# A change to a kernel

A Trainium2 kernel in raw Bass. Each change is traced through the code before it is run; then its result is given, and at the end why.

## The inputs

From the reference program:

~~~python
kernel_name = 'mk_xattn_ffn_d2_seqx_r4_24dd04'
~~~

The reference program's inputs, by name, type and shape:

~~~text
x: float32 [16, 256, 256]
ctx_1024: float32 [16, 120, 256]
fside_BxSxS2_0: float32 [16, 256, 120]
mask_BxS2_bf1: bool [16, 120]
L0_xattn_Wq: float32 [1024, 256]
L0_xattn_Wkv: float32 [2048, 256]
L0_xattn_Wout: float32 [256, 1024]
L0_xattn_b_out: float32 [256]
L0_ffn_Wg: float32 [8, 256]
L0_ffn_W1: float32 [8, 512, 256]
L0_ffn_W2: float32 [8, 256, 512]
L0_ffn_W3: float32 [8, 512, 256]
L1_xattn_Wq: float32 [256, 256]
L1_xattn_bq: float32 [256]
L1_xattn_Wk: float32 [256, 256]
L1_xattn_bk: float32 [256]
L1_xattn_Wv: float32 [256, 256]
L1_xattn_bv: float32 [256]
L1_xattn_beta_risk: float32 []
L1_xattn_beta_prio: float32 []
L1_xattn_beta_impl: float32 []
L1_ffn_weight: float32 [256, 256]
L1_ffn_aux_weight1: float32 [256, 256]
L1_ffn_aux_weight2: float32 [256, 256]
L1_ffn_bias: float32 [256]
~~~

## The kernel

This version passes the check below. Parts that the changes do not touch are left out, as marked.

~~~python
import itertools
from collections import namedtuple
from contextlib import ExitStack
import concourse.bass as bass
from concourse import mybir
ALU = mybir.AluOpType
ACT = mybir.ActivationFunctionType
AX = mybir.AxisListType
F32 = mybir.dt.float32
F32R = mybir.dt.float32r
I32 = mybir.dt.int32
U32 = mybir.dt.uint32
# ... lines 13 to 15 left out
P = 128
B, S, D = 16, 256, 256
J = 120
H, DH = 16, 64
INNER = H * DH
TT = S // P
KD = D // P
MI = INNER // P
GROUPS = 4
HG = H // GROUPS
NT = B * TT
E, CAP, HID = 8, 512, 512
QT = CAP // P
# ... lines 29 to 48 left out
class Batch4:
# ... lines 50 to 55 left out
    def real(self):
        return not isinstance(self.n, int) or 0 <= self.n < B
    def at_least(self, n):
        return not isinstance(self.n, int) or self.n >= n
def pipeline(eng, body):
    for n in range(-1, 4):
        body(Batch(0, n))
    with eng.Fori(2, (B - 2) // 2) as i:
        for c in range(2):
# ... lines 65 to 71 stand in the diff
        def ps(name):
            return ctx.enter_context(nc.psum_tensor("ap_" + name, [P, 512], F32))
        def sem(name):
            return ctx.enter_context(nc.semaphore("a_" + name))
# ... lines 76 to 86 left out
        xres = [sb(f"xres{n}", [P, TT, D]) for n in range(2)]
# ... lines 88 to 90 left out
        mask8 = sb("mask8", [P, B * J], U8)
        bias = sb("bias", [P, B, J], BF16)
        xt = [sb(f"xt{n}", [P, KD, S]) for n in range(2)]
        xth = [sb(f"xth{n}", [P, KD, S], F32R) for n in range(2)]
        xtl = [sb(f"xtl{n}", [P, KD, S], F32R) for n in range(2)]
        qt = [sb(f"qt{n}", [P, MI, S]) for n in range(2)]
# ... lines 97 to 99 left out
        negmax = [sb(f"negmax{n}", [P, 2, TT * 2]) for n in range(2)]
        den = [sb(f"den{n}", [P, 2, TT * 2]) for n in range(2)]
        rden = [sb(f"rden{n}", [P, 2, TT * 2]) for n in range(2)]
        pt = [sb(f"pt{n}", [J, 2, 2, S]) for n in range(2)]
# ... lines 104 to 110 stand in the diff
        var = [sb(f"var{n}", [P, TT]) for n in range(2)]
        rstd_x = [sb(f"rstd_b{n}", [P, TT]) for n in range(2)]
        rstd_x1 = [sb(f"rstd_second{n}", [P, TT]) for n in range(2)]
        sim_ps = [ps("sim0"), ps("sim1")]
        t_ps = [ps("t0"), ps("t1")]
# ... lines 116 to 134 left out
        x1_done, xn1_done = sem("x1_done"), sem("xn1_done")
        kinds = ("v", "k", "q", "y", "x1t", "gate")
        made = {k: sem("made_" + k) for k in kinds}
        xres_ready = sem("xres_ready")
        out = {k: x1_done if k == "y" else sem("out_" + k) for k in kinds}
        xt_hi, xt_lo = sem("xt_hi"), sem("xt_lo")
        sim_done, biased, maxed, shifted = sem("sim_done"), sem("biased"), sem("maxed"), sem("shifted")
        exped, summed, inverted, normed = sem("exped"), sem("summed"), sem("inverted"), sem("normed")
        pt_made, pt_out = sem("pt_made"), sem("pt_out")
# ... lines 144 to 150 stand in the diff
        xn1_out = xn1_dram.rearrange("(b t p) c -> b p t c", p=P, t=TT)
        JOBS = ([[("k", 0, 2), ("k", 0, 3), ("q", 1, 0)],
                 [("q", 1, 1), ("q", 1, 2), ("x1t", -2, 0)],
                 [("y", -1, 0), ("v", 1, 0)],
                 [("q", 1, 3), ("v", 1, 1), ("gate", -2, 0)]],
                [[("q", 1, 0), ("q", 1, 1)],
                 [("q", 1, 2), ("q", 1, 3), ("x1t", -2, 0)],
                 [("y", -1, 0), ("k", 1, 0)],
                 [("k", 1, 1), ("v", 1, 0), ("v", 1, 1), ("gate", -2, 0)]])
        PARTS = {"v": 2, "k": 2, "q": 4, "y": 1, "x1t": 1, "gate": 1}
        flat = [(par, g, n) for par in range(2) for g in range(GROUPS) for n in range(len(JOBS[par][g]))]
# ... lines 162 to 167 left out
        def before_last(beta, g, n):
            for at in range(flat.index((beta.par, g, n)) - 2, -2 * len(flat), -2):
                par, g0, n0 = flat[at % len(flat)]
                kind, rel, part = JOBS[par][g0][n0]
                b = beta.shift(2 * (at // len(flat)) + par - beta.par + rel)
                if b.real() and not (kind == "y" and final(b)):
                    return kind, b, part
# ... lines 175 to 180 stand in the diff
            return isinstance(b.n, int) and b.n == B - 2
        def output_at(b, bank, t):
            return sim_ps[t][:, 0:D] if final(b) else bank[:, t * D:(t + 1) * D]
        def columns(name):
            n = int(name[1])
            return slice(512 * n, 512 * n + 512) if name[0] == "v" else slice(256 * n, 256 * n + 256)
# ... lines 187 to 198 left out
        def groups(beta, g):
            late = (beta.shift(-1), g + 2) if g < 2 else (beta, g - 2)
# ... lines 201 to 205 left out
        def _(sp):
# ... lines 207 to 216 left out
            def load_context(b):
                if b.at_least(2):
                    sp.wait_ge(ctx_lo, b.turn)
                sp.dma_start(ctxt[:, :, :, :], io["ctxp"][b.turn]).then_inc(ctx_in, 16)
            def load_piece(name):
                src = {"q": io["wqt"], "k": io["wkt"], "v": io["wvt"], "o": io["wot"]}[name[0]]
                src = src[:, 4 * int(name[1]):4 * int(name[1]) + 4, :] if name[0] == "o" else src[:, int(name[1])]
                if name[0] == "o":
                    sp.wait_ge(wv_lo, int(name[1]) + 1)
# ... lines 226 to 232 stand in the diff
                load_piece(name)
            load_context(Batch(0, 0))
            load_piece("k0")
# ... lines 236 to 240 left out
            sp.dma_start(mask8[:, :], io["mask"].rearrange("(a b) j -> a (b j)", a=1).to_broadcast([P, B * J])).then_inc(mask_in, 16)
# ... lines 242 to 244 left out
            sp.dma_start(bout[:, :], io["bout"].rearrange("(a c) -> a c", a=1).to_broadcast([P, D])).then_inc(small_in, 16)
            sp.dma_start(wgt[:, :, :], io["wgt"]).then_inc(small_in, 16)
            load_piece("o0")
            load_piece("o1")
            def block_of(beta):
                c = beta.shift(2)
                if c.real() and c.at_least(2):
                    load_x(c)
                    load_rows(c)
                    if c.par == 0:
# ... lines 255 to 261 stand in the diff
                if beta.shift(1).real():
                    load_residual(beta.shift(1))
# ... lines 264 to 270 stand in the diff
                (lh, ll), (rh, rl) = lhs, rhs
                nc.tensor.matmul(out_ap, lh, rh, start=start, stop=False)
                nc.tensor.matmul(out_ap, lh, rl, start=False, stop=False)
# ... lines 274 to 277 left out
            for n in range(4):
                pe.wait_ge(w_in[PIECES[n]], 16)
                for k in range(KD):
                    last = nc.tensor.matmul((t_ps + pv_ps)[n][:, 0:256], average[:, :],
                                            raw(PIECES[n])[:, k, :], start=k == 0, stop=k == KD - 1)
                last.then_inc(mean_made, 1)
            def output(b, bank, first, last_group, tiles=range(TT)):
                pe.wait_ge(o_hi, nth(b, last_group))
                pe.wait_ge(o_lo, nth(b, last_group))
                for t in tiles:
                    rows = slice(t * P, (t + 1) * P)
                    for m in range(2 * first, 2 * last_group):
                        last = mm3(output_at(b, bank, t), (oth[:, m, rows], otl[:, m, rows]),
                                   (wo[0][:, m, :], wo[1][:, m, :]), m == 0, m == MI - 1)
                return last
            def job(beta, g, n):
                kind, rel, part = JOBS[beta.par][g][n]
                b = beta.shift(rel)
                if not b.real():
# ... lines 297 to 303 stand in the diff
                if not b.at_least(1) and kind == "v":
                    pe.wait_ge(wv_lo, part + 1)
                if kind == "v":
                    if part == 0:
                        pe.wait_ge(ctx_lo, b.turn + 1)
                    for k in range(KD):
                        cols = slice(part * 512, part * 512 + 512)
                        last = mm3(bank[0:J, :], (ctxh[:, k, p, :], ctxl[:, k, p, :]),
                                   (wv[0][:, k, cols], wv[1][:, k, cols]), k == 0, k == KD - 1)
                elif kind == "k":
                    if part == 0:
                        pe.wait_ge(ctx_lo, b.turn + 1)
                    for m in range(2):
                        mi = 2 * part + m
                        cols = slice(mi * P, mi * P + P)
                        for k in range(KD):
                            last = mm3(bank[:, m * 2 * J:(m + 1) * 2 * J], (wk[0][:, k, cols], wk[1][:, k, cols]),
                                       (ctxh[:, k, :, :].rearrange("p a j -> p (a j)"), ctxl[:, k, :, :].rearrange("p a j -> p (a j)")),
                                       k == 0, k == KD - 1)
                elif kind == "q":
                    if part == 0:
                        pe.wait_ge(xt_lo, b.n + 1)
                    for m in range(2):
                        mi = 2 * part + m
                        cols = slice(mi * P, mi * P + P)
                        for k in range(KD):
                            last = mm3(bank[:, m * S:(m + 1) * S], (wq[0][:, k, cols], wq[1][:, k, cols]),
                                       (xth[p][:, k, :], xtl[p][:, k, :]), k == 0, k == KD - 1)
                elif kind == "y":
                    if not b.at_least(1):
# ... lines 334 to 351 stand in the diff
                last.then_inc(made[kind], 1)
            def sim(b, g):
                pe.wait_ge(out["k"], 2 * (b.n - b.par) + g + 1)
# ... lines 355 to 358 left out
                for t in range(TT):
                    for hh in range(2):
                        for odd in range(2):
                            m, rows = 2 * g + hh, slice(DH * odd, DH * odd + DH)
                            at = (t * 2 + hh) * J
                            last = nc.tensor.matmul(sim_ps[odd][:, at:at + J], qt[b.par][rows, m, t * P:(t + 1) * P],
                                                    kt[rows, m, b.par, :], start=True, stop=True)
# ... lines 366 to 380 left out
            def values(b, g):
# ... lines 382 to 389 left out
                for hh in range(2):
                    for odd in range(2):
                        h = HG * g + 2 * hh + odd
                        last = nc.tensor.matmul(pv_ps[g % 2][DH * odd:DH * odd + DH, hh * S:(hh + 1) * S],
                                                v[b.par][:, h * DH:h * DH + DH], pt[g % 2][:, odd, hh, :],
                                                start=True, stop=True)
                last.then_inc(pv_done, 1)
            def last_batch(beta, g):
                bank = job_bank(beta, 2, 0)
# ... lines 399 to 405 stand in the diff
                    values(beta.shift(-1), 3)
                elif g == 2:
                    sim(beta, 2)
                    output(beta.shift(-1), bank, 2, 3, range(1))
                    transposes(beta, 0)
                    output(beta.shift(-1), bank, 3, 4, range(1))
# ... lines 412 to 418 left out
            def block_of(beta):
                for g in range(GROUPS):
# ... lines 421 to 454 left out
        def _(act):
            def lead(name):
# ... lines 457 to 460 left out
                nc.scalar.copy(piece(name, 0), raw(name)).then_inc(w_hi, 1)
            def lead_x(b):
                act.wait_ge(xt_in[b.par], 16 * (b.turn + 1))
                if b.at_least(2):
                    act.wait_ge(made["q"], 4 * (b.n - 1))
                nc.scalar.copy(xth[b.par][:, :, :], xt[b.par][:, :, :]).then_inc(xt_hi, 1)
            def lead_context(b):
                act.wait_ge(ctx_in, 16 * (b.turn + 1))
                if b.at_least(2):
                    act.wait_ge(made["v"], 2 * b.n)
                    act.wait_ge(made["k"], 2 * b.n)
                nc.scalar.copy(ctxh[:, :, :, :], ctxt[:, :, :, :]).then_inc(ctx_hi, 1)
# ... lines 473 to 478 left out
            def job(beta, g, n):
                kind, rel, part = JOBS[beta.par][g][n]
                b = beta.shift(rel)
# ... lines 482 to 488 stand in the diff
                    nc.scalar.copy(v[p][:, part * 512:part * 512 + 512], bank[0:J, :]).then_inc(out["v"], 1)
                elif kind == "k":
                    if b.at_least(2):
                        act.wait_ge(sim_done, 2 * nth(b.shift(-1), part) + 2)
                    nc.scalar.copy(kt[:, 2 * part:2 * part + 2, :, :].rearrange("p a b j -> p (a b j)"),
                                   bank[:, 0:4 * J]).then_inc(out["k"], 1)
                elif kind == "q":
                    if part == 0 and b.at_least(2):
                        act.wait_ge(sim_done, 2 * nth(b.shift(-2), GROUPS))
                    nc.scalar.copy(qt[p][:, 2 * part:2 * part + 2, :].rearrange("p a b -> p (a b)"),
                                   bank[:, :]).then_inc(out["q"], 1)
# ... lines 500 to 506 stand in the diff
                    act.wait_ge(pt_made, 2 * n + odd + 1)
                    if odd == 0 and (b.at_least(1) or g >= 2):
                        act.wait_ge(pv_done, n - 1)
                    nc.scalar.copy(pt[g % 2][:, odd, :, :].rearrange("p a b -> p (a b)"),
                                   t_ps[odd][0:J, :]).then_inc(pt_out, 1)
# ... lines 512 to 518 stand in the diff
                n = nth(b, g)
                if g == 0 and odd == 0:
                    act.wait_ge(rstd_done[0], b.n + 1)
                act.wait_ge(shifted, 2 * n + odd + 1)
# ... lines 523 to 526 left out
            def block_of(beta):
                for g in range(GROUPS):
# ... lines 529 to 560 left out
        def _(pool):
            pool.memset(average[:, :], 1.0 / D).then_inc(consts_set, 1)
            pool.memset(neghalf[:, :], -0.5).then_inc(consts_set, 1)
            pool.memset(ident[:, :], 0.0).then_inc(consts_set, 1)
# ... lines 565 to 578 left out
            def shift(b, g):
                n = nth(b, g)
                for odd in range(2):
                    pool.wait_ge(maxed, 2 * n + odd + 1)
                    ap = prob[g % 4][:, odd, :, :]
                    nc.gpsimd.tensor_tensor(ap, ap, negmax[g % 2][:, odd, :].unsqueeze(2).to_broadcast([P, TT * 2, J]),
                                            ALU.add).then_inc(shifted, 1)
# ... lines 586 to 592 left out
            def add_output_bias(b):
# ... lines 594 to 596 left out
                nc.gpsimd.tensor_tensor(xres[b.par][:, :, :], xres[b.par][:, :, :],
                                        bout[:, :].unsqueeze(1).to_broadcast([P, TT, D]), ALU.add).then_inc(xres_ready, 1)
# ... lines 599 to 624 left out
        def _(dve):
            def lower(out_ap, whole, hi, signal):
                return nc.vector.tensor_tensor(out_ap, whole, hi.bitcast(F32), ALU.subtract).then_inc(signal, 1)
            def statistics(which, b, src):
# ... lines 629 to 637 left out
                if which == 0:
                    if b.at_least(1):
                        dve.wait_ge(rstd_done[0], b.n)
                    nc.vector.tensor_scalar(var[0][:, :], mv[0][:, :, 1], float(DH), DH * EPS, ALU.mult, ALU.add).then_inc(var_done[0], 1)
                else:
                    nc.vector.tensor_scalar(var[1][:, :], mv[1][:, :, 1], EPS, None, ALU.add).then_inc(var_done[1], 1)
# ... lines 644 to 664 left out
            for j in range(3):
                nc.vector.memset(steps[:, 15, j:j + 1], 2 * j + 2).then_inc(steps_set, 1)
            nc.vector.memset(steps[:, 16, :], 1).then_inc(steps_set, 1)
            nc.vector.memset(steps[:, 17, :], 0).then_inc(steps_set, 1)
            dve.wait_ge(steps_set, 5)
            nc.vector.tensor_scalar(steps[:, 14, :], steps[:, 15, :], 2, None, ALU.logical_shift_left).then_inc(steps_set, 1)
            dve.wait_ge(steps_set, 6)
            nc.vector.tensor_scalar(steps[:, 12:14, :], steps[:, 14:16, :], 4, None, ALU.logical_shift_left).then_inc(steps_set, 1)
            dve.wait_ge(steps_set, 7)
            nc.vector.tensor_scalar(steps[:, 8:12, :], steps[:, 12:16, :], 8, None, ALU.logical_shift_left).then_inc(steps_set, 1)
            dve.wait_ge(steps_set, 8)
            nc.vector.tensor_scalar(steps[:, 1:8, :], steps[:, 9:16, :], 16, None, ALU.logical_shift_left).then_inc(steps_set, 1)
# ... lines 677 to 693 left out
            nc.vector.tensor_scalar(bias[:, :, :].rearrange("p b j -> p (b j)"), mask8[:, :], -NEG, NEG,
                                    ALU.mult, ALU.add).then_inc(bias_set, 1)
# ... lines 696 to 698 left out
            def job(beta, g, n):
                kind, rel, part = JOBS[beta.par][g][n]
                b = beta.shift(rel)
                if not b.real() or kind not in ("y", "gate"):
# ... lines 703 to 721 stand in the diff
                    dve.wait_ge(rstd_done[1], b.n + 1)
                    for t in range(TT):
                        last = nc.vector.tensor_scalar(scores[:, :, bass.ds(TT * b.n + t, 1)].rearrange("p e t -> p (e t)"),
                                                       bank[:, t * E:(t + 1) * E], rstd_x1[p][:, t:t + 1], None, ALU.mult)
                    last.then_inc(out["gate"], 1)
            def add_bias(b, g):
# ... lines 728 to 730 left out
                for odd in range(2):
# ... lines 732 to 734 left out
                    nc.vector.tensor_tensor(prob[g % 4][:, odd, :, :], sim_ps[odd][:, 0:4 * J].rearrange("p (a j) -> p a j", j=J),
                                            bias[:, bass.ds(b.n, 1), :].to_broadcast([P, 4, J]), ALU.add).then_inc(biased, 1)
# ... lines 737 to 744 left out
            def sums(b, g):
# ... lines 746 to 749 left out
                nc.vector.tensor_reduce(den[g % 2][:, :, :], prob[g % 4][:, :, :, :], AX.X, ALU.add).then_inc(summed, 1)
# ... lines 751 to 757 left out
            def last_batch(beta, g):
# ... lines 759 to 767 left out
                else:
# ... lines 769 to 776 left out
                    dve.wait_ge(xn1_stored[beta.shift(-1).par], 16 * beta.shift(-1).turn)
            def block_of(beta):
                for g in range(GROUPS):
# ... lines 780 to 786 left out
                    before = (b.shift(-1), GROUPS - 1) if g == 0 else (b, g - 1)
# ... lines 788 to 813 left out
                        rest_x(beta.shift(2))
                    if g == 3 and d.real():
                        if d.at_least(2):
# ... lines 817 to 823 stand in the diff
    RING = 4
    ROUNDS = 17
    FIRST = float(NT * P // 2)
    with ExitStack() as ctx:
        def sb(name, shape, dt=F32):
            return ctx.enter_context(nc.sbuf_tensor("r_" + name, shape, dt))
        def ps(name):
            return ctx.enter_context(nc.psum_tensor("rp_" + name, [P, 512], F32))
        def sem(name):
            return ctx.enter_context(nc.semaphore("r_" + name))
        wide = [P, E, NT]
        both = [P, E, 2, NT]
        ones = sb("ones", [P, P], BF16)
        before = sb("before", [P, P], BF16)
# ... lines 838 to 854 left out
        gsum, count = sb("gsum", [P, E]), sb("count", [P, E])
# ... lines 856 to 898 left out
        ranked, onehot, gathered, found_set, spread, slots_set = late.ranked, late.onehot, late.gathered, late.found_set, late.spread, late.slots_set
        first_gathered = late.first_gathered
        folded, fold_read, bc_set = sem("folded"), sem("fold_read"), sem("bc_set")
# ... lines 902 to 908 stand in the diff
            names += [f"v{2 * i}", f"v{2 * i + 1}", f"k{i}", f"w{i}"]
        shares = [(name, n) for name in names for n in range(SHARES[name[0]])]
        ends = list(itertools.accumulate(THREES))
        FILL = [[(name, None) for name in (EARLY[n] if n < len(EARLY) else ())] + shares[ends[n] - THREES[n]:ends[n]] for n in range(len(THREES))]
        block = ctx.enter_context(nc.Block())
        @block.sync
        def _(sp):
            def load_context(i):
                if i >= 2:
                    sp.wait_ge(ctx_lo, i - 1)
                sp.dma_start(ctxt[i % 2][:, :, :, :], io["ctxp"][i]).then_inc(ctx_in[i % 2], 16)
            sp.dma_start(wq_n[:, :, :], io["wq1"]).then_inc(fold_in[0], 16)
            sp.dma_start(wk_n[:, :, :], io["wk1"]).then_inc(fold_in[0], 16)
            sp.dma_start(bq[:, :], io["bq"]).then_inc(small_in, 16)
            sp.dma_start(bk[:, :], io["bk"]).then_inc(small_in, 16)
            sp.dma_start(wv_t[:, :, :], io["wv1t"]).then_inc(wv_in, 16)
            load_context(0)
            sp.dma_start(w_t[:, :, :], io["ffwt"]).then_inc(fold_in[1], 16)
            sp.dma_start(a1_n[:, :, :], io["ffa1"]).then_inc(fold_in[1], 16)
            load_context(1)
            sp.dma_start(a2_n[:, :, :], io["ffa2"]).then_inc(a2_in, 16)
            for n in range(2):
                sp.dma_start(wraw[n][:, :, :], io["we"][n]).then_inc(expert_in, 16)
# ... lines 932 to 935 left out
        def _(pool):
            pool.memset(blocks[:, :], 1.0).then_inc(consts, 1)
            pool.wait_ge(consts, 1)
            pool.affine_select(out=blocks[:, :].rearrange("p (e t) -> p e t", e=E), in_=blocks[:, :].rearrange("p (e t) -> p e t", e=E),
                               compare_op=ALU.is_ge, fill=0.0, base=0, pattern=[[-16, E], [0, 16]], channel_multiplier=1).then_inc(consts, 1)
            pool.wait_ge(consts, 2)
            pool.affine_select(out=blocks[:, :].rearrange("p (e t) -> p e t", e=E), in_=blocks[:, :].rearrange("p (e t) -> p e t", e=E),
                               compare_op=ALU.is_ge, fill=0.0, base=15, pattern=[[16, E], [0, 16]], channel_multiplier=-1).then_inc(consts, 1)
# ... lines 944 to 961 left out
            pool.memset(before[:, :], -1.0).then_inc(consts, 1)
# ... lines 963 to 975 left out
            pool.memset(late.A[:, 3, :, :], 0.0).then_inc(consts, 1)
# ... lines 977 to 1012 left out
            beside(16)
            lower_context(6)
            beside(ROUNDS)
# ... lines 1016 to 1021 stand in the diff
                                        in_offset=bass.IndirectOffsetOnAxis(ap=slots[:, 0, q:q + 1], axis=0)).then_inc(first_gathered, 16)
        @block.tensor
        def _(pe):
# ... lines 1025 to 1097 left out
            def spread_peaks():
                pe.wait_ge(max_set, 1)
                nc.tensor.matmul(v_ps[1][:, 0:P], peak[:, 0:1].to_broadcast([P, P]), ident[:, :], start=True, stop=True).then_inc(max_all, 1)
            def fill(n):
                for name, part in FILL[n]:
                    if name == "peak":
                        spread_peaks()
                    elif name == "warm":
                        for _ in range(5):
                            nc.tensor.matmul(m_ps[:, 0:P], ident[:, :], ident[:, :], start=True, stop=True)
                    elif name[:7] == "columns":
                        fold_columns(int(name[7]))
                    elif name[:4] == "fold":
                        fold_squares(int(name[4]), [int(name[5])])
                    else:
                        {"k": second_keys, "w": second_bias, "v": second_values}[name[0]](int(name[1:]), part)
# ... lines 1114 to 1134 left out
            for n in range(ROUNDS):
                tally(n)
                fill(n)
            pe.wait_ge(limits_set, 1)
            nc.tensor.transpose(fold_ps[:, 0:P], limits[:, :].bitcast(F32), ident[:, :]).then_inc(limits_turned, 1)
            fill(ROUNDS)
# ... lines 1141 to 1144 left out
            nc.tensor.matmul(cnt_ps[0][:, :], before[:, :], split[:, :, :, :].rearrange("p e s t -> p (e s t)"),
                             start=True, stop=True).then_inc(counted, 1)
            fill(ROUNDS + 1)
            one_hots(0, fold_ps)
            pe.wait_ge(quarter_set, 5)
            pe.wait_ge(fold_read, 3)
# ... lines 1151 to 1157 stand in the diff
        @block.scalar
        def _(act):
            def lead(out_ap, whole):
                nc.scalar.copy(out_ap, whole).then_inc(weight_hi, 1)
            def lead_context(i):
# ... lines 1163 to 1167 left out
                nc.scalar.copy(ctxh[i % RING][:, :, :, :], ctxt[i % 2][:, :, :, :]).then_inc(ctx_hi, 1)
            def lead_expert(part):
                if part == 0:
                    act.wait_ge(expert_in, 32)
                e, w, cols = part // 4, part // 2 % 2, slice((part % 2) * HID, (part % 2 + 1) * HID)
                nc.scalar.copy(up_h[e][:, w, cols], wraw[e][:, w, cols]).then_inc(expert_hi, 1)
# ... lines 1174 to 1196 left out
            def read_values(b):
                act.wait_ge(v_made, b + 1)
                nc.scalar.copy(values[:, b, :], v_ps[b % 2][0:J, 0:D]).then_inc(v_read, 1)
            def read_ffn():
                act.wait_ge(folded, 4)
                nc.scalar.copy(ffn_w[:, :, :].rearrange("p a b -> p (a b)"), square_ps[2][:, :]).then_inc(fold_read, 1)
            def read(n):
                for name, part in FILL[n]:
                    if name == "fold21":
                        read_ffn()
                    elif part == SHARES.get(name[0], 0) - 1:
                        {"k": read_keys, "w": read_bias, "v": read_values}[name[0]](int(name[1:]))
            act.wait_ge(quarter_set, 1)
            for n in range(4):
                rows = slice(32 * n, 32 * n + 32)
                nc.scalar.copy(quarter[rows, 96:128], ident[rows, rows]).then_inc(quarter_set, 1)
# ... lines 1213 to 1220 left out
            nc.scalar.copy(bqb[:, :, :], bq[:, :].unsqueeze(2).to_broadcast([P, KD, P])).then_inc(bc_set, 1)
# ... lines 1222 to 1229 left out
            nc.scalar.copy(w2b[:, :, :], column_ps[:, 2:4].unsqueeze(2).to_broadcast([P, KD, P])).then_inc(bc_set, 1)
            nc.scalar.copy(u_mean[:, :], column_ps[:, 5:6]).then_inc(u_set, 1)
# ... lines 1232 to 1249 left out
            read(12)
            read(13)
            lead_context(5)
            read(14)
            lead_context(6)
            read(15)
            lead_context(7)
            read(16)
            lead_expert(4)
            read(17)
            act.wait_ge(grown_set, 1)
            nc.scalar.activation(grown[:, :, :], grown[:, :, :], ACT.Exp).then_inc(grown_set, 1)
            read(18)
            for part in (5, 6, 7):
                lead_expert(part)
            read(19)
        @block.vector
        def _(dve):
            V = nc.vector
            done = [0]
            def then(ins):
                done[0] += 1
# ... lines 1272 to 1288 left out
            V.tensor_tensor(cand[:, :], flipped[:, :].to_broadcast([P, 3]), steps[:, 1, :], ALU.bitwise_xor).then_inc(cand_set, 1)
            def two_bits(n, thresholds):
                t = slice(0, thresholds)
                reach(n, thresholds)
                V.tensor_tensor(pre[:, t], cand[:, t], flips[:, n, t], ALU.bitwise_xor).then_inc(pre_set, 1)
                if n == 2:
                    V.tensor_reduce(peak[:, :], turned[:, :], AX.X, ALU.max).then_inc(max_set, 1)
                if n == 6:
                    dve.wait_ge(max_all, 1)
                    V.tensor_reduce(expert_max[:, :], v_ps[1][:, 0:P].rearrange("p (e r) -> p e r", e=E), AX.X, ALU.max).then_inc(max_set, 1)
# ... lines 1299 to 1308 left out
            dve.wait_ge(cand_set, ROUNDS + 1)
# ... lines 1310 to 1315 left out
            V.tensor_tensor(split[:, :, 0, :], scores[:, :, :], least, ALU.is_gt).then_inc(split_set, 1)
            V.tensor_tensor(split[:, :, 1, :], scores[:, :, :], least, ALU.is_equal).then_inc(split_set, 1)
            flat = "p e s t -> p (e s t)"
            dve.wait_ge(consts, VALUES)
            dve.wait_ge(counted, ROUNDS + 1)
            then(V.tensor_tensor_scan(running[:, :, :, :].rearrange(flat), keep[:, :, :, :].rearrange(flat), cnt_ps[1][:, :],
                                      0.0, ALU.mult, ALU.add))
            dve.wait_ge(counted, ROUNDS + 2)
# ... lines 1324 to 1346 left out
            def read_slots(n, bank):
                lo, hi = OF[n]
                dve.wait_ge(spread, n + 1)
                V.tensor_scalar(slots[:, lo:hi, :], bank[:, 0:QT * (hi - lo)].rearrange("p (e q) -> p e q", q=QT), FIRST, None,
                                ALU.add).then_inc(slots_set, 1)
# ... lines 1352 to 1367 left out
            V.tensor_reduce(gsum[:, :], grown[:, :, :], AX.X, ALU.add).then_inc(grown_sum, 1)
# ... lines 1369 to 1383 left out
def second_layer(nc, io, ctx, x2_dram, out_dram, ident, second, small, sems, homes, banks, ended):
    _, keys_m, keys_bias, values, ffn_w, _ = second
    SC = D ** -0.5
    def sb(name, shape, dt=F32):
        return ctx.enter_context(nc.sbuf_tensor("l_" + name, shape, dt))
# ... lines 1389 to 1392 left out
    def sem(name):
        return sems[SECOND_SEMAPHORES.index(name)]
# ... lines 1395 to 1438 left out
    def second_sync(sp):
# ... lines 1440 to 1467 left out
        for n in range(2):
            sp.wait_ge(stored[n], 16 * (B // 2))
    def second_tensor(pe):
        def transposes(which, b):
# ... lines 1472 to 1477 left out
            rows = (x2, x3)[which][b.c % 4]
# ... lines 1479 to 1483 left out
        def scores(b):
# ... lines 1485 to 1530 left out
    def second_scalar(act):
# ... lines 1532 to 1538 left out
        def xt_copy(which, b):
# ... lines 1540 to 1542 left out
            nc.scalar.copy(xt[which][:, :, :].rearrange(flat), xt_ps[which][:, :]).then_inc(xt_out[which], 1)
# ... lines 1544 to 1551 left out
        def pt_copy(b):
# ... lines 1553 to 1555 left out
            nc.scalar.copy(pt[:, :], pt_ps[0:J, 0:S]).then_inc(pt_out, 1)
# ... lines 1557 to 1573 left out
    def second_gpsimd(pool):
# ... lines 1575 to 1577 left out
        def rsqrt(n):
            rows = slice(int(not n.real()), 1 + int(n.shift(-3).real()))
            pool.wait_ge(mv_done, n.n + 1)
            nc.gpsimd.tensor_tensor(var[:, rows, :], mv[n.c % 2][:, rows, :, 1], eps[:, rows, :], ALU.add).then_inc(var_done, 1)
            pool.wait_ge(var_done, n.n + 1)
            nc.gpsimd.tensor_tensor(rstd[n.c % 4][:, rows, :], var[:, rows, :], neghalf[:, rows, :], ALU.pow).then_inc(rstd_done, 1)
        def add_keys(b):
            pool.wait_ge(sided_a, b.n + 1)
            nc.gpsimd.tensor_tensor(sided[b.c % 2][:, :, :], sided[b.c % 2][:, :, :],
                                    keys_bias[:, bass.ds(b.n, 1), :].to_broadcast([P, TT, J]), ALU.add).then_inc(sided_b, 1)
# ... lines 1588 to 1682 left out
def experts_and_second_layer(nc, io, x1_dram, xn1_dram, out_dram, ident, expert_max, expert_inv, weights, slots, xg, second, small, late):
# ... lines 1684 to 1687 left out
    with ExitStack() as ctx:
        def sb(name, shape, dt=F32):
            return ctx.enter_context(nc.sbuf_tensor("e_" + name, shape, dt))
        def ps(name):
            return ctx.enter_context(nc.psum_tensor("ep_" + name, [P, 512], F32))
        def sem(name):
            return ctx.enter_context(nc.semaphore("e_" + name))
# ... lines 1695 to 1706 left out
        t_ps = [ps("t0"), ps("t1")]
# ... lines 1708 to 1732 left out
        def _(sp):
            sp.dma_start(wg[:, :, :].rearrange("p e c -> p (e c)"), io["wg"].rearrange("(a e) c -> a (e c)", a=1).to_broadcast([P, E * D])).then_inc(small_in, 16)
            sp.dma_start(betas[:, :], io["betas"].unsqueeze(0).to_broadcast([P, 3])).then_inc(second_small_in, 16)
            sp.dma_start(bias_w[:, :], io["ffb"].unsqueeze(0).to_broadcast([P, D])).then_inc(second_small_in, 16)
            sp.dma_start(value_bias[:, :], io["bv"].rearrange("(a c) -> a c", a=1).to_broadcast([J, D])).then_inc(second_small_in, 16)
            def load(i, c):
                sp.dma_start(wraw[c][:, :, :], io["we"][2 * i + c]).then_inc(w_in[c], 16)
# ... lines 1740 to 1745 left out
        def _(pool):
            def gather(i, c):
                e = 2 * i + c
                if e == 5:
                    pool.wait_ge(late.slots_set, 3)
                for q in range(QT):
                    pool.indirect_dma_start(out=xg[c][:, q, :], out_offset=None, in_=xn1_dram,
                                            in_offset=bass.IndirectOffsetOnAxis(ap=slots[:, e, q:q + 1], axis=0)).then_inc(x_in[c], 16)
            def scatter(e):
# ... lines 1755 to 1758 left out
                for q in range(QT):
# ... lines 1760 to 1763 left out
                    pool.indirect_dma_start(out=x1_dram, out_offset=bass.IndirectOffsetOnAxis(ap=slots[:, e, q:q + 1], axis=0),
                                            in_=y[c][:, q, :], in_offset=None, compute_op=ALU.add).then_inc(added[c], 16)
# ... lines 1766 to 1790 left out
        def _(pe):
# ... lines 1792 to 1796 left out
            def turn(i, c):
                e = 2 * i + c
                if isinstance(e, int) and e == 0:
                    pe.wait_ge(late.first_gathered, 16 * QT)
# ... lines 1801 to 1827 left out
            def down(e, c):
# ... lines 1829 to 1832 left out
                if isinstance(e, int) and e == 0:
                    pe.wait_ge(late.slots_set, 3)
                for q in range(QT):
                    if not (isinstance(e, int) and e == 0) and q % 2 == 0:
                        pe.wait_ge(y_done, 2 * e - 1 + q // 2)
                    for m in range(HT):
                        rows, cols = slice(q * P, (q + 1) * P), slice(m * D, (m + 1) * D)
# ... lines 1840 to 1844 left out
            def late_one_hots():
                pe.wait_ge(late.onehot, 3)
# ... lines 1847 to 1849 left out
                last.then_inc(late.gathered, 1)
            def late_spread():
                pe.wait_ge(late.found_set, 3)
# ... lines 1853 to 1855 left out
                last.then_inc(late.spread, 1)
# ... lines 1857 to 1890 left out
        def _(act):
            def leading(i, c):
                e = 2 * i + c
                for k in range(KD):
# ... lines 1895 to 1897 left out
                    nc.scalar.copy(xgh[:, k, :], t_ps[k][:, :]).then_inc(t_hi, 1)
# ... lines 1899 to 1913 left out
            def body(i, c):
                e = 2 * i + c
                there = not (isinstance(i, int) and i == E // 2 - 1 and c == 1)
                for m in range(HT):
# ... lines 1918 to 1923 left out
                    if m == 0:
                        nc.scalar.copy(down_h[c][:, :], wraw[c][:, 2, :]).then_inc(down_hi, 1)
                    if m in (1, 2) and there and not (isinstance(e, int) and e == 0):
                        if m == 1:
                            act.wait_ge(w_in[1 - c], 16 * (i + c))
                        nc.scalar.copy(up_h[1 - c][:, m - 1, :], wraw[1 - c][:, m - 1, :]).then_inc(up_hi, 1)
# ... lines 1930 to 1932 left out
                    nc.scalar.copy(hh[c][:, m, :], hid[m % 2][:, :]).then_inc(h_hi, 1)
# ... lines 1934 to 1948 left out
        def _(dve):
            V = nc.vector
            V.tensor_scalar(negmax[:, :], expert_max[:, :], -1.0, None, ALU.mult).then_inc(signs, 1)
            V.tensor_scalar(halfinv[:, :], expert_inv[:, :], 0.5, None, ALU.mult).then_inc(signs, 1)
            def score(i, c):
                e = 2 * i + c
                if isinstance(e, int) and e == 0:
                    dve.wait_ge(late.first_gathered, 16 * QT)
# ... lines 1957 to 1966 left out
            def rest(i, c):
                e = 2 * i + c
                for k in range(KD):
                    dve.wait_ge(t_hi, 2 * e + (k + 1))
                    V.tensor_tensor(xgl[:, k, :], t_ps[k][:, :], xgh[:, k, :].bitcast(F32), ALU.subtract).then_inc(t_lo, 1)
# ... lines 1972 to 1974 left out
            def late_own_blocks():
                dve.wait_ge(late.gathered, 3)
                V.tensor_tensor(late.found[:, :, :], y_ps[0][:, 0:48].rearrange("p (e b) -> p e b", e=3), late.own[:, 0:3, :],
                                ALU.mult).then_inc(late.found_set, 1)
            def late_slots():
                dve.wait_ge(late.spread, 3)
                V.tensor_scalar(slots[:, 5:, :], y_ps[1][:, 0:3 * QT].rearrange("p (e q) -> p e q", q=QT), float(NT * P // 2), None,
                                ALU.add).then_inc(late.slots_set, 1)
            rest(0, 0)
            def body(i, c):
# ... lines 1985 to 1991 left out
                for m in range(HT):
                    dve.wait_ge(tanh_done, HT * e + (m + 1))
                    V.scalar_tensor_tensor(out=hid[m % 2][:, :], in0=hid[m % 2][:, :], scalar=1.0, in1=u_ps[m % 2][:, :],
                                           op0=ALU.add, op1=ALU.mult).then_inc(gated_done, 1)
# ... lines 1996 to 2021 left out
            V.tensor_tensor(coef[:, :], betas[:, 0:1], betas[:, 1:2], ALU.add).then_inc(betas_added, 1)
# ... lines 2023 to 2032 left out
def layout(inputs):
# ... lines 2034 to 2036 left out
    ctx = a["ctx_1024"].transpose(0, 2, 1).reshape(B, KD, P, J).transpose(0, 2, 1, 3)
# ... lines 2038 to 2049 left out
def program(nc, io, out_dram):
    x1_dram = nc.dram_tensor("x1", [B * S, D], F32, kind="Internal").ap()
    xn1_dram = nc.dram_tensor("xn1", [B * S, D], F32, kind="Internal").ap()
    with ExitStack() as ctx:
        def sb(name, shape, dt=F32):
            return ctx.enter_context(nc.sbuf_tensor(name, shape, dt))
# ... lines 2056 to 2062 stand in the diff
                  sb("second_values", [J, B, D]), sb("second_ffn", [P, KD, D]), sb("second_value_bias", [J, D]))
        with ExitStack() as of_experts:
            def ring(name, shape, dt):
                return [of_experts.enter_context(nc.sbuf_tensor(f"{name}{n}", shape, dt)) for n in range(2)]
            weights = (ring("expert_raw", [P, 3, KD * HID], F32), ring("expert_up_hi", [P, 2, KD * HID], F32R),
                       ring("expert_up_lo", [P, 2, KD * HID], F32R), ring("expert_down_hi", [P, KD * HID], F32R),
                       ring("expert_down_lo", [P, KD * HID], F32R))
            slots = of_experts.enter_context(nc.sbuf_tensor("slots", [P, E, QT], U32))
            xg = ring("tokens", [P, QT, D], F32)
            def kept(name, shape, dt):
                return of_experts.enter_context(nc.sbuf_tensor("late_" + name, shape, dt))
            late = Late(kept("low", [P, E, NT], F16), kept("high", [P, E, NT], F16), kept("values_of", [P, 32, NT], F16),
# ... lines 2075 to 2081 stand in the diff
    import concourse.bacc as bacc
    from concourse.bass_utils import run_bass_kernel_spmd
    nc = bacc.Bacc("TRN2", target_bir_lowering=False, num_devices=1)
    arrays, io = {}, {}
    for name, a in layout(inputs).items():
        a = np.ascontiguousarray(a)
        arrays[f"in_{name}"] = a
        io[name] = nc.dram_tensor(f"in_{name}", a.shape, mybir.dt.from_np(a.dtype), kind="ExternalInput").ap()
    out_dram = nc.dram_tensor("out", [B, S, D], F32, kind="ExternalOutput").ap()
    program(nc, io, out_dram)
    result = run_bass_kernel_spmd(nc, [arrays], core_ids=[0])
    return result.results[0]["out"]
~~~

## The check

Each version is built for the chip and then run in the instruction-level simulator with its race detector on. The run must end, and the outputs must be finite and agree with the reference within bounds. A version can fail by a data race, a semaphore race, a deadlock, NaN or inf, wrong values, a read of memory that it has not written, or a refusal by the build. The simulator fills memory that was never written with NaN and refuses most reads of bytes that still belong to an earlier tile. The race detector takes semaphore waits and drains, with what follows from them, as order. Queue order serves between TensorE's matmuls and transposes, except in the row-tile case below; on another engine it does not order a compute instruction's write after an earlier compute instruction's read, whatever the distance. It also counts as data races, when nothing orders them, two engines on one PSUM bank and 32-partition quadrant, reads included; two matmuls from different row tiles of one tiling mode into one bank and quadrant; and two Pool instructions in which different Q7 cores both read or both write the same 16 partitions, the cores being counted from each operand's start partition. A wait on an engine's compute instruction covers its earlier compute instructions. Most reads of SBUF or PSUM bytes last written under another tensor's name are refused, padding included.

## Change 1, to the kernel above

~~~diff
--- before.py
+++ after.py
@@ -65,7 +65,7 @@
             body(Batch(i, c))
     for n in range(B - 2, B + 2):
         body(Batch(0, n))
-def first_attention(nc, io, x1_dram, xn1_dram, ident, scores, steps, flips):
+def first_attention(nc, io, x1_dram, xn1_dram, ident, scores, steps, flips, last_rows, last_rows_stored):
     with ExitStack() as ctx:
         def sb(name, shape, dt=F32):
             return ctx.enter_context(nc.sbuf_tensor("a_" + name, shape, dt))
@@ -104,7 +104,7 @@
         oth = sb("oth", [P, MI, S], F32R)
         otl = sb("otl", [P, MI, S], F32R)
         x1 = [sb(f"x1{n}", [P, TT, D]) for n in range(2)]
-        xn1 = [sb(f"xn1{n}", [P, TT, D]) for n in range(2)]
+        xn1 = [sb("xn1", [P, TT, D]), last_rows]
         x1t = sb("x1t", [P, KD, S])
         bn = [sb(f"bn{n}", [P, TT, 6]) for n in range(2)]
         mv = [sb(f"mv{n}", [P, TT, 2]) for n in range(2)]
@@ -144,7 +144,7 @@
         pv_done, o_hi, o_lo = sem("pv_done"), sem("o_hi"), sem("o_lo")
         x1_stored = [sem(f"x1_stored{n}") for n in range(2)]
         steps_set = sem("steps_set")
-        xn1_stored = [sem(f"xn1_stored{n}") for n in range(2)]
+        xn1_stored = [sem("xn1_stored"), last_rows_stored]
         x_dram = io["x"].rearrange("b (t p) c -> b p t c", p=P)
         xt_dram = io["xt"]
         x1_out = x1_dram.rearrange("(b t p) c -> b p t c", p=P, t=TT)
@@ -175,6 +175,8 @@
             return None
         def count(kind, b, part):
             return PARTS[kind] * b.n + part + 1
+        def released(kind, b, part):
+            return TT * (b.n + 1) if kind in ("y", "x1t") else count(kind, b, part)
         def final(b):
             return isinstance(b.n, int) and b.n == B - 1
         def next_to_last(b):
@@ -226,7 +228,7 @@
                 sp.dma_start(raw(name), src).then_inc(w_in[name], 16)
             def load_residual(b):
                 if b.at_least(2):
-                    sp.wait_ge(x1_done, b.n - 1)
+                    sp.wait_ge(x1_done, TT * (b.n - 1))
                 sp.dma_start(xres[b.par][:, :, :], x_dram[b.n]).then_inc(xres_in[b.par], 16)
             load_x(Batch(0, 0))
             for name in ("q0", "q1", "q2", "q3"):
@@ -255,7 +257,7 @@
                         load_context(c)
                 b = beta.shift(-2)
                 if b.real():
-                    sp.wait_ge(x1_done, b.n + 1)
+                    sp.wait_ge(x1_done, TT * (b.n + 1))
                     sp.dma_start(x1_out[b.n], x1[b.par][:, :, :]).then_inc(x1_stored[b.par], 16)
                     sp.wait_ge(xn1_done, b.n + 1)
                     sp.dma_start(xn1_out[b.n], xn1[b.par][:, :, :]).then_inc(xn1_stored[b.par], 16)
@@ -264,7 +266,7 @@
             pipeline(sp, block_of)
             for n in range(2):
                 sp.wait_ge(x1_stored[n], 16 * (B // 2))
-                sp.wait_ge(xn1_stored[n], 16 * (B // 2))
+            sp.wait_ge(xn1_stored[0], 16 * (B // 2))
         @block.tensor
         def _(pe):
             def mm3(out_ap, lhs, rhs, start, stop):
@@ -297,7 +299,7 @@
                     return
                 before = before_last(beta, g, n)
                 if before:
-                    pe.wait_ge(out[before[0]], count(*before))
+                    pe.wait_ge(out[before[0]], released(*before))
                 bank, p = job_bank(beta, g, n), b.par
                 if not b.at_least(1) and kind in "qk":
                     pe.wait_ge(w_lo, PIECES.index(f"{kind}{part}") + 1)
@@ -334,18 +336,25 @@
                         pe.wait_ge(w_lo, len(PIECES) - 2)
                     if final(b):
                         output(b, bank, 2, 3)
-                    last = output(b, bank, 3 if final(b) else 0, GROUPS, range(1, TT) if next_to_last(b) else range(TT))
+                    if final(b):
+                        for t in range(TT):
+                            output(b, bank, 3, GROUPS, range(t, t + 1)).then_inc(made["y"], 1)
+                        return
+                    output(b, bank, 0, GROUPS, range(1, TT) if next_to_last(b) else range(TT)).then_inc(made["y"], TT)
+                    return
                 elif kind == "x1t":
-                    pe.wait_ge(x1_done, b.n + 1)
                     for t in range(TT):
+                        pe.wait_ge(x1_done, TT * b.n + t + 1 if final(b) else TT * (b.n + 1))
                         for k in range(KD):
                             last = nc.tensor.transpose(bank[:, k * S + t * P:k * S + (t + 1) * P],
                                                        x1[p][:, t, k * P:(k + 1) * P], ident[:, :])
+                        last.then_inc(made["x1t"], 1)
+                    return
                 else:
-                    pe.wait_ge(out["x1t"], b.n + 1)
                     if not b.at_least(1):
                         pe.wait_ge(centred, 5)
                     for t in range(TT):
+                        pe.wait_ge(out["x1t"], TT * b.n + t + 1 if final(b) else TT * (b.n + 1))
                         for k in range(KD):
                             last = nc.tensor.matmul(bank[:, t * E:(t + 1) * E], x1t[:, k, t * P:(t + 1) * P],
                                                     wgt[:, k, :], start=k == 0, stop=k == KD - 1)
@@ -399,7 +408,7 @@
                 if g == 1:
                     sim(beta, 1)
                     before = before_last(beta, 2, 0)
-                    pe.wait_ge(out[before[0]], count(*before))
+                    pe.wait_ge(out[before[0]], released(*before))
                     output(beta.shift(-1), bank, 0, 2, range(1))
                     transposes(beta.shift(-1), 3)
                     job(beta, 1, 2)
@@ -482,7 +491,8 @@
                 if not b.real() or kind in ("y", "gate"):
                     return
                 bank, p = job_bank(beta, g, n), b.par
-                act.wait_ge(made[kind], count(kind, b, part))
+                if kind != "x1t":
+                    act.wait_ge(made[kind], count(kind, b, part))
                 if kind == "v":
                     if part == 0 and b.at_least(2):
                         act.wait_ge(pv_done, nth(b.shift(-2), GROUPS))
@@ -500,7 +510,14 @@
                 elif kind == "x1t":
                     if b.at_least(1):
                         act.wait_ge(made["gate"], b.n)
-                    nc.scalar.copy(x1t[:, :, :].rearrange("p a b -> p (a b)"), bank[:, :]).then_inc(out["x1t"], 1)
+                    if final(b):
+                        for t in range(TT):
+                            rows = slice(t * P, (t + 1) * P)
+                            act.wait_ge(made["x1t"], TT * b.n + t + 1)
+                            nc.scalar.copy(x1t[:, :, rows], bank[:, :].rearrange("p (a b) -> p a b", a=KD)[:, :, rows]).then_inc(out["x1t"], 1)
+                        return
+                    act.wait_ge(made["x1t"], TT * (b.n + 1))
+                    nc.scalar.copy(x1t[:, :, :].rearrange("p a b -> p (a b)"), bank[:, :]).then_inc(out["x1t"], TT)
             def pt_copy(b, g):
                 n = nth(b, g)
                 for odd in range(2):
@@ -512,7 +529,7 @@
             def out_leading(b, g):
                 n = nth(b, g)
                 if g == 0 and b.at_least(1):
-                    act.wait_ge(made["y"], b.n)
+                    act.wait_ge(made["y"], TT * b.n)
                 act.wait_ge(pv_done, n + 1)
                 nc.scalar.copy(oth[:, 2 * g:2 * g + 2, :].rearrange("p a b -> p (a b)"), pv_ps[g % 2][:, :]).then_inc(o_hi, 1)
             def exps(b, g, odd):
@@ -703,19 +720,20 @@
                     return
                 bank, p = job_bank(beta, g, n), b.par
                 if kind == "y":
-                    dve.wait_ge(made["y"], b.n + 1)
+                    if not final(b):
+                        dve.wait_ge(made["y"], TT * (b.n + 1))
                     dve.wait_ge(xres_ready, b.n + 1)
                     if b.at_least(2):
                         dve.wait_ge(x1_stored[p], 16 * b.turn)
-                        dve.wait_ge(made["x1t"], b.n - 1)
+                        dve.wait_ge(made["x1t"], TT * (b.n - 1))
                     if final(b):
                         for t in range(TT):
-                            last = nc.vector.tensor_tensor(x1[p][:, t, :], output_at(b, bank, t), xres[p][:, t, :], ALU.add)
-                        last.then_inc(x1_done, 1)
+                            dve.wait_ge(made["y"], TT * b.n + t + 1)
+                            nc.vector.tensor_tensor(x1[p][:, t, :], output_at(b, bank, t), xres[p][:, t, :], ALU.add).then_inc(x1_done, 1)
                     else:
                         nc.vector.tensor_tensor(x1[p][:, :, :], bank[:, :].rearrange("p (t c) -> p t c", t=TT),
-                                                xres[p][:, :, :], ALU.add).then_inc(x1_done, 1)
-                    dve.wait_ge(x1_done, b.n + 1)
+                                                xres[p][:, :, :], ALU.add).then_inc(x1_done, TT)
+                    dve.wait_ge(x1_done, TT * (b.n + 1))
                     statistics(1, b, x1[p])
                 else:
                     dve.wait_ge(made["gate"], b.n + 1)
@@ -817,7 +835,7 @@
                             dve.wait_ge(xn1_stored[d.par], 16 * d.turn)
                         normal_x1(d)
             pipeline(dve, block_of)
-def route(nc, io, ident, scores, expert_max, expert_inv, second, weights, xn1_dram, slots, xg, steps, flips, late):
+def route(nc, io, ident, scores, expert_max, expert_inv, second, weights, xn1_dram, slots, xg, steps, flips, late, last_rows_stored):
     gt, keys_m, keys_bias, values, ffn_w, _ = second
     wraw, up_h, up_l, down_h, down_l = weights
     PAIRS = B // 2
@@ -902,7 +920,7 @@
         summed, meaned, parts_set, u_set = sem("summed"), sem("meaned"), sem("parts_set"), sem("u_set")
         k_made, k_read, w_made, w_read, v_made, v_read = (sem(n) for n in ("k_made", "k_read", "w_made", "w_read", "v_made", "v_read"))
         EARLY = (("warm",), ("fold00",), ("fold01",), ("columns0",), ("columns1", "peak"), ("fold10",), ("fold11",), (), (), ("fold20",), ("fold21",))
-        THREES = (0, 0, 0, 0, 0, 0, 0, 3, 3, 2, 2, 6, 6, 6, 6, 6, 4, 3, 16, 17)
+        THREES = (0, 0, 0, 0, 0, 0, 0, 5, 5, 2, 2, 6, 6, 6, 6, 6, 4, 3, 16, 10, 2, 1)
         SHARES = {"v": 2, "k": 4, "w": 2}
         names = ["v0", "v1", "v2", "v3", "k0", "w0", "k1", "w1"]
         for i in range(2, PAIRS):
@@ -1016,6 +1034,7 @@
             lower_context(7)
             pool.wait_ge(counted, ROUNDS + 1)
             lower_expert(4)
+            pool.wait_ge(last_rows_stored, 16 * (B // 2))
             pool.wait_ge(slots_set, 1)
             for q in range(QT):
                 pool.indirect_dma_start(out=xg[0][:, q, :], out_offset=None, in_=xn1_dram,
@@ -1151,7 +1170,9 @@
             spread_out(0, sum_ps)
             fill(ROUNDS + 2)
             one_hots(1, cnt_ps[0])
+            fill(ROUNDS + 3)
             spread_out(1, cnt_ps[1])
+            fill(ROUNDS + 4)
             pe.wait_ge(slots_set, 1)
             pe.wait_ge(grown_sum, 1)
             nc.tensor.matmul(sum_ps[:, 0:E], onesf[:, :], gsum[:, :], start=True, stop=True).then_inc(grown_sum, 1)
@@ -2056,7 +2077,9 @@
         ident = sb("ident", [P, P])
         scores = sb("scores", [P, E, NT])
         steps, flips = sb("search_steps", [P, 18, 3], U32), sb("search_flips", [P, 17, 3], U32)
-        first_attention(nc, io, x1_dram, xn1_dram, ident, scores, steps, flips)
+        last_rows = sb("last_rows", [P, TT, D])
+        last_rows_stored = ctx.enter_context(nc.semaphore("last_rows_stored"))
+        first_attention(nc, io, x1_dram, xn1_dram, ident, scores, steps, flips, last_rows, last_rows_stored)
         expert_max, expert_inv = sb("expert_max", [P, E]), sb("expert_inv", [P, E])
         small = (sb("second_betas", [P, 3]), sb("second_coef", [P, 1]), sb("second_bias_w", [P, D]))
         second = (sb("second_fold", [P, KD, D]), sb("second_keys", [P, B * KD, J]), sb("second_bias", [P, B, J]),
@@ -2075,7 +2098,7 @@
                         kept("token_of", [P, NT], F16), kept("own", [P, 4, 16], F32), kept("quarter", [P, P + 96], F16),
                         kept("A", [P, 4, 32, NT], F16), kept("C", [P, 3, 16, NT], F16), kept("found", [P, 3, 16], F16),
                         *(of_experts.enter_context(nc.semaphore("late_" + name)) for name in Late._fields[9:]))
-            route(nc, io, ident, scores, expert_max, expert_inv, second, weights, xn1_dram, slots, xg, steps, flips, late)
+            route(nc, io, ident, scores, expert_max, expert_inv, second, weights, xn1_dram, slots, xg, steps, flips, late, last_rows_stored)
             experts_and_second_layer(nc, io, x1_dram, xn1_dram, out_dram, ident, expert_max, expert_inv, weights, slots, xg, second, small, late)
 def kernel(**inputs):
     import numpy as np
~~~

### Trace

1. The hunks in order.
 - `first_attention` takes `last_rows` and `last_rows_stored`. `xn1[1]` becomes the outer buffer and `xn1_stored[1]` the outer semaphore.
 - `released` gives `TT * (b.n + 1)` for kinds y and x1t.
 - Sync waits on `x1_done` are scaled by TT. The end-of-stage wait on `xn1_stored[1]` goes.
 - TensorE `job` uses `released`. The final y signals per tile. x1t waits and signals per tile, and gate waits per tile on `out["x1t"]`.
 - `last_batch` uses `released`.
 - ScalarE copies x1t per tile for the final batch. `out_leading` waits `TT * b.n`.
 - VectorE does the final adds per tile and increments by TT otherwise.
 - In `route`, `THREES` goes from 20 entries to 22. Pool waits for `last_rows_stored`. TensorE gains `fill(ROUNDS + 3)` and `fill(ROUNDS + 4)`.
 - `program` allocates the buffer and the semaphore.

2. Does the deferred store of batch 15 stay safe? `last_rows` is allocated before `first_attention` and lives through the program, so its 2 * 256 * 4 = 2048 bytes per partition are not reused under the store. Batches 1, 3, ..., 15 make 8 stores and the semaphore ends at 128. Pool waits `16 * (B // 2)` = 128 before the first gather from `xn1_dram`. The full count means that all eight landed. Later gathers are issued from the same Pool queue after that wait. Even batches are covered by `sp.wait_ge(xn1_stored[0], 16 * (B // 2))`. The first stage's VectorE waits use `16 * d.turn` on the same object. No early read of the rows follows.

3. Do the scaled counts agree? Batch 0 gives `x1_done` = 2, batch 7 gives 16, batch 14 gives 30, and batch 15 gives 31 and then 32. `load_residual(b)` needs batch b-2 finished, which is 2 * (b-1); the line has that. For b = 15, `made["x1t"]` must show batch 13, which is 28 = `TT * (b.n - 1)`. `out_leading` for b needs y of b-1, which is 2 * b. Each semaphore has increments from one engine only. The Trainium skill speaks of compute increments of 1, and increments of 2 appear here; no quoted rule refuses them, so some doubt stays on that point.

4. The final y. `output_at` puts tile t in `sim_ps[t]`, so the tiles lie in different banks. With `first` = 3 the loop runs m = 6, 7 and ends with stop at m = 7. Tile 0 increments `made["y"]` to 31, and VectorE reads `sim_ps[0]` while TensorE writes `sim_ps[1]`. The banks are disjoint and the overlap is harmless. Batch 14 runs `range(1, TT)` and signals TT on its last matmul, which follows tile 0's work on the same queue.

5. The final x1t, b = 15, reached at beta = 17, g = 1 through `("x1t", -2, 0)`. `pipeline` calls the body with `Batch(0, n)` for n up to B + 1 = 17, so `final(b)` is true. TensorE does this:
 - t = 0: waits `x1_done` >= 31, transposes into columns 0:128 and 256:384 of `bank`, and increments `made["x1t"]` to 31.
 - t = 1: waits `x1_done` >= 32, transposes into columns 128:256 and 384:512 of the same `bank`, and increments to 32.
 ScalarE waits `made["x1t"]` >= `TT * b.n + t + 1` = 31 and then reads `bank[...][:, :, rows]` for tile 0.

6. Are the tile-0 copy and the tile-1 transposes ordered? The bank is one [P, 512] fp32 view, 2048 bytes per partition, so all the columns are in one PSUM bank and all four quadrants are used. Between its two tiles TensorE has only the `x1_done` wait. That semaphore comes from VectorE adds which wait for `made["y"]`, `xres_ready`, `x1_stored` and `made["x1t"]` of batch 13. None waits for ScalarE's copy of batch 15. In the other direction the copy needs only 31, not 32. `before_last` is waited on before tile 0 and concerns an older occupant of the bank. So a ScalarE read and a TensorE write of one bank and quadrant are unordered. Disjoint columns do not help: the Trainium skill's PSUM page makes the hazard bank × quadrant and says that such pairs raise `PSUM_COLLISION`. The earlier single copy waited for both tiles, and the non-final branch still does with `TT * (b.n + 1)`.

7. Gate for the final batch. Tile 0's matmuls read `x1t[:, k, 0:128]` after `out["x1t"]` = 31 while ScalarE may write columns 128:256 of SBUF. The bytes are disjoint. VectorE reads the gate bank only after `made["gate"]`, incremented behind both tiles. The x1 reads of tile 0 beside VectorE's add of tile 1 are disjoint too.

8. `THREES`. Shares: 16 v × 2 + 8 k × 4 + 8 w × 2 = 80. The new sum is 5+5+2+2+30+4+3+16+10+2+1 = 80. Length is 22, and TensorE fills 17, 18, 19, 20, 21. The `names` tail is v14, v15, k7, w7. The last three shares are k7 part 3, w7 part 0 and w7 part 1. So `FILL[20]` = k7/3, w7/0 and `FILL[21]` = w7/1.

9. Who reads those out of PSUM? ScalarE's `read(n)` calls `read_keys` or `read_bias` at the last part of a name. The printed tail is `read(18)`, `lead_expert` for 5, 6, 7, `read(19)`, and directly after it `@block.vector`. No `read(20)` or `read(21)` stands after it and the diff adds none. `read_keys(7)` and `read_bias(7)` therefore have no call in the printed tail. The second layer reads `keys_bias[:, bass.ds(b.n, 1), :]`, for b = 14 and 15 as well, which nothing would have written. That is a second fault, of kind G, in a later stage.

10. Weighing. The bank conflict of step 6 exists on every schedule, since no wait joins the two accesses, and it lies in the first stage. The missing read-outs of step 9 bite only in the second layer, much later in the run. The counts and the deferred store hold. The forecast is a data race on the x1t PSUM bank at batch 15, with an unwritten read as the alternative should that race go unreported.

Verdict before the run: it fails with a data race (chance of passing: 3 in 100).

### Result

The version failed with a data race.

~~~text
PsumBankConflict: PSUM bank conflict (core 0): PE WRITE(ap_job1) and the earlier Activation READ(ap_job1) both use PSUM bank 7, partitions 0-31, and nothing orders them: the earlier instruction is Activation instruction #628 and engine PE is only synchronized with Activation instructions through #627.
Prior Instruction I-3439 : ACT TensorCopy wait:S[a_made_x1t]>=31 out=[dt.float32@a_x1t_set:[[512, 128], [256, 2], [1, 128]]] in=[dt.float32@ap_job1_set:[[512, 128], [256, 2], [1, 128]]]  update:S[a_out_x1t]++1
Current Instruction I-2616 :  PE Matmult wait:S[a_x1_done]>=32 out=[dt.float32@ap_job1_set+128:[[512, 128], [1, 128]]] in=[dt.float32@ident_set:[[128, 128], [1, 128]], dt.float32@a_x11_set+256:[[512, 128], [1, 128]]] start_tensor_calc=True stop_tensor_calc=True is_transpose=True tile_size=(128, 128) tile_position=(0, 0) 
~~~

## Trying a fix

Step 6 found it: ScalarE's tile-0 copy, released at `made["x1t"]` 31, reads `ap_job1` (bank 7) while the tile-1 transpose needs only `x1_done` 32. That transpose must also wait for `out["x1t"]` 31. Step 9's missing `read(20)` and `read(21)` are mended too.

~~~diff
--- before.py
+++ after.py
@@ -346,4 +346,6 @@
                     for t in range(TT):
                         pe.wait_ge(x1_done, TT * b.n + t + 1 if final(b) else TT * (b.n + 1))
+                        if final(b) and t > 0:
+                            pe.wait_ge(out["x1t"], TT * b.n + t)
                         for k in range(KD):
                             last = nc.tensor.transpose(bank[:, k * S + t * P:k * S + (t + 1) * P],
@@ -1285,4 +1287,6 @@
                 lead_expert(part)
             read(19)
+            read(20)
+            read(21)
         @block.vector
         def _(dve):
~~~

The wait for 31 puts tile 0's copy before tile 1's transposes, and the copy itself needs only tile 0 and an older gate, so no cycle arises. The gate shares the bank but already waits for 32 through `released`. The two added reads match `FILL[20]` and `FILL[21]`. The remaining risk is in left-out lines: bank sharing around the new fills, earlier shares in `THREES`, or unscaled waits. A pass is more likely than not. Chance of passing: 66 in 100.

The patched version passed the check.

The pass bears out the added wait as a cure for the conflict: it supplies the missing order. The patched version was not run on a chip. It gives up the overlap of tile 0's copy with tile 1's transposes; a bank per tile, as `output_at` gives y, is another place to mend. That the gate shares the bank rests on the left-out `job_bank`. No run tested the two added reads alone.

## Why change 1 failed

The deciding rule is in the message and the Trainium skill's PSUM page: two engines must not be in one bank and quadrant together, even at disjoint columns. Before the change one signal, raised after both tiles, released one copy of the whole bank. A chip would be harmed when the accesses overlap: the page measures `PSUM_COLLISION` and mostly wrong data for the reader.

The trace in hindsight. The forecast was right. Steps 5 and 6 decided it: they name the pair, the waits and the missing order that the message reports.

Step 9's second fault never showed in a run, since the failing version stopped earlier. The patched version adds `read(20)` and `read(21)`, but no run had the first repair without them. That the missing calls leave `keys_bias` unwritten for batches 14 and 15 rests partly on the bodies of `read_keys` and `read_bias`, which are left out. Step 3's doubt about increments of 2 is settled for the check, since the patched version keeps `.then_inc(x1_done, TT)`. Step 7 errs on the gate's timing: for the gate of batch 15 `before_last` returns x1t of batch 15, so `released` makes TensorE wait for `out["x1t"]` >= 32 before either tile, and no gate matmul runs beside ScalarE's tile-1 copy.

To carry over. When one wait for a whole PSUM bank is split into a wait per tile, check whether the producer's next tile writes a bank and 32-partition quadrant that the consumer may still be reading with no wait between the two, since disjoint columns do not separate them. When a schedule list grows, check that every engine that walks it gets the new indices.
